# A change to a kernel

A Trainium2 kernel in raw Bass. Each change is traced through the code before it is run; then its result is given, and at the end why.

## The inputs

From the reference program:

~~~python
kernel_name = 'mk_recurrent_d1_jaxref_r8_b968c3'
_drawn_inputs = setup_inputs
def setup_inputs(seed: int=0):
    np.random.seed(seed)
    _w = jnp.asarray
    def _L0_attn_setup():
        import jax, jax.numpy as jnp
        import numpy as np
        H, P, N, DM = (32, 64, 64, 128)
        DI = H * P
        TH = H * (N // 2)
        DPROJ = 2 * DI + 2 * N + H + TH + H
        def _rms(x, w, eps=1e-05):
            return x * jax.lax.rsqrt(jnp.mean(x * x, -1, keepdims=True) + eps) * w
        key = jax.random.key(seed)
        ks = jax.random.split(key, 5)
        return {'u': jax.random.normal(ks[0], (2, 256, DM), jnp.float32), 'in_proj_w': jax.random.normal(ks[1], (DPROJ, DM), jnp.float32) * (1.0 / np.sqrt(DM)), 'dt_bias': jax.random.normal(ks[2], (H,), jnp.float32), 'A_log': jnp.log(jax.random.uniform(ks[3], (H,), jnp.float32, 1.0, 16.0)), 'D': jnp.ones((H,), jnp.float32), 'B_norm_w': jnp.ones((N,), jnp.float32), 'C_norm_w': jnp.ones((N,), jnp.float32), 'B_bias': jnp.ones((H, N), jnp.float32), 'C_bias': jnp.ones((H, N), jnp.float32), 'norm_w': jnp.ones((DI,), jnp.float32), 'out_proj_w': jax.random.normal(ks[4], (DM, DI), jnp.float32) * (1.0 / np.sqrt(DI))}
    _L0_attn_in = _L0_attn_setup()
    def _L0_ffn_setup():
        import jax, jax.numpy as jnp
        import numpy as np
        FP8_E4M3_MAX = 448.0
        def fake_quant_fp8(t):
            amax = jnp.max(jnp.abs(t))
            scale = FP8_E4M3_MAX / jnp.maximum(amax, 1e-12)
            q = (t * scale).astype(jnp.float8_e4m3fn).astype(jnp.float32)
            return q / scale
        key = jax.random.key(seed)
        k1, k2, k3 = jax.random.split(key, 3)
        d_in, d_out = (128, 128)
        x = jax.random.normal(k1, (4, 1024, d_in), dtype=jnp.float32)
        weight = jax.random.normal(k2, (d_out, d_in), dtype=jnp.float32) * (1.0 / np.sqrt(d_in))
        bias = jax.random.normal(k3, (d_out,), dtype=jnp.float32) * 0.01
        return {'x': x, 'weight': weight, 'bias': bias}
    _L0_ffn_in = _L0_ffn_setup()
    _d = {'L0_attn_u': _L0_attn_in['u'], 'L0_attn_in_proj_w': _L0_attn_in['in_proj_w'], 'L0_attn_dt_bias': _L0_attn_in['dt_bias'], 'L0_attn_A_log': _L0_attn_in['A_log'], 'L0_attn_D': _L0_attn_in['D'], 'L0_attn_B_norm_w': _L0_attn_in['B_norm_w'], 'L0_attn_C_norm_w': _L0_attn_in['C_norm_w'], 'L0_attn_B_bias': _L0_attn_in['B_bias'], 'L0_attn_C_bias': _L0_attn_in['C_bias'], 'L0_attn_norm_w': _L0_attn_in['norm_w'], 'L0_attn_out_proj_w': _L0_attn_in['out_proj_w'], 'L0_ffn_weight': _L0_ffn_in['weight'], 'L0_ffn_bias': _L0_ffn_in['bias']}
    _x0 = _d['L0_attn_u']
    _d['L0_attn_u'] = jax.random.normal(jax.random.fold_in(jax.random.key(seed), 1), (4, 1024, 128), dtype=_x0.dtype)
    del _x0
    return _d
def setup_inputs(seed=0):
    import zlib
    import numpy as np
    out = dict(_drawn_inputs(seed))
    spreads = {'L0_attn_D': (1.0, 0.6),
     'L0_attn_B_norm_w': (1.0, 0.6),
     'L0_attn_C_norm_w': (1.0, 0.6),
     'L0_attn_B_bias': (1.0, 0.6),
     'L0_attn_C_bias': (1.0, 0.6),
     'L0_attn_norm_w': (1.0, 0.2)}
    factors = {'L0_ffn_bias': 8.0}
    for name, (base, spread) in spreads.items():
        noise = np.random.default_rng([zlib.crc32(name.encode()), seed]).standard_normal(out[name].shape)
        drawn = base * np.exp(spread * noise) if base else spread * noise
        out[name] = jnp.asarray(drawn.astype(out[name].dtype))
    for name, factor in factors.items():
        out[name] = (out[name] * factor).astype(out[name].dtype)
    return out
~~~

## The kernel

This version passes the check below. Parts that the changes do not touch are left out, as marked.

~~~python
from contextlib import ExitStack
import concourse.bass as bass
from concourse import mybir
F32 = mybir.dt.float32
BF16 = mybir.dt.bfloat16
FP8 = mybir.dt.float8e4
ALU = mybir.AluOpType
ACT = mybir.ActivationFunctionType
AX = mybir.AxisListType
P = 128
H, HD, N, DM = 32, 64, 64, 128
DI = H * HD
BATCH, L = 4, 1024
TOK = BATCH * L
NC = TOK // P
CS = 4
ST = CS * P
NS = TOK // ST
NQ = H // 4
NP = H // 2
SPB = L // ST
EPS = 1e-5
PI = 3.14159274
TWO_PI = 6.283185
# ... lines 25 to 30 stand in the diff
def prepare(nc, K, dram, scratch, cum_stored):
    u, w_in, dt_bias, a_log, d_skip, b_norm, c_norm, b_bias, c_bias, norm_w, w_out, ffn_w, ffn_b = dram
    xn_d, tc_d, bc_d, cum_d = scratch
    with ExitStack() as ctx:
        def sb(name, shape, dt=F32):
            return ctx.enter_context(nc.sbuf_tensor(name, shape, dt))
        def sem(name):
            return ctx.enter_context(nc.semaphore(name))
        ps = [ctx.enter_context(nc.psum_tensor(f"a_ps{i}", [P, 512], F32)) for i in range(6)]
        ps_bf = [ctx.enter_context(nc.psum_tensor(f"a_psbf{i}", [P, 8, P], BF16)) for i in range(2)]
# ... lines 41 to 43 left out
        tcT = sb("a_tcT", [P, TOK])
# ... lines 45 to 61 left out
        wnc = sb("a_wnc", [P, 1])
# ... lines 63 to 68 stand in the diff
        consts = sem("a_consts")
# ... lines 70 to 79 left out
        pe_m = sem("a_pe_m")
# ... lines 81 to 86 stand in the diff
        ident = K["ident"]
        @block.sync
        def _(sp):
# ... lines 90 to 118 left out
            sp.wait_ge(v_m, 2)
            sp.dma_start(xn_d.rearrange("s p t -> p s t"), xnT[:].rearrange("p (s t) -> p s t", s=NS)).then_inc(stored, 16)
            sp.dma_start(tc_d.rearrange("s p t -> p s t"), tcT[:].rearrange("p (s t) -> p s t", s=NS)).then_inc(stored, 16)
            sp.wait_ge(v_m, 5)
# ... lines 123 to 130 stand in the diff
            n = [0]
            def link(ins):
                n[0] += 1
                ins.then_inc(pch, 1)
                pool.wait_ge(pch, n[0])
            link(nc.gpsimd.memset(ident[:], 0.0))
            link(nc.gpsimd.affine_select(out=ident[:], in_=ident[:], compare_op=ALU.not_equal, fill=1.0, base=0,
                                         pattern=[[-1, P]], channel_multiplier=1))
# ... lines 139 to 153 left out
            link(nc.gpsimd.affine_select(out=K["mask"][:].rearrange("p (c t) -> p c t", c=CS),
                                         in_=K["mask"][:].rearrange("p (c t) -> p c t", c=CS), compare_op=ALU.is_ge,
                                         fill=MASKED, base=0, pattern=[[0, CS], [1, P]], channel_multiplier=-1))
            link(nc.gpsimd.memset(sel[:], 0.0))
            for i in range(3):
                link(nc.gpsimd.affine_select(out=sel[:], in_=sel[:], compare_op=ALU.not_equal, fill=1.0,
                                             base=-32 * i, pattern=[[-1, H]], channel_multiplier=1))
            link(nc.gpsimd.tensor_copy(K["pick"][0:3 * H, :].rearrange("k (h d) -> k h d", d=P),
                                       bcast(sel[:].unsqueeze(2), [3 * H, H, P])))
            link(nc.gpsimd.memset(K["cols"][:, 0:1], PI / 2))
            link(nc.gpsimd.memset(K["cols"][:, 1:2], MAGIC))
            link(nc.gpsimd.memset(K["goes_on"][:], 1.0))
            for i in range(BATCH):
# ... lines 167 to 178 stand in the diff
        groups.append([stage2[:, 0:P], stage2[0:2 * H, 9 * P:10 * P], stage2[:, 10 * P:11 * P], prm[0:80, :]])
        for g in range(2):
            groups.append([stage2[:, (1 + 4 * g + i) * P:(2 + 4 * g + i) * P] for i in range(4)])
# ... lines 182 to 186 left out
        def _(pe):
# ... lines 188 to 247 left out
            for i in range(2):
                nc.tensor.matmul(ps[2 + i][:], mats[:, 0, :], s[2][:, 512 * i:512 * i + 512], start=True, stop=True)
                last = nc.tensor.matmul(ps[4 + i][:], ones[:, 0:P], s[2][:, 512 * i:512 * i + 512], start=True, stop=True)
            last.then_inc(pe_m, 1)
            pe.wait_ge(v_m, 7)
            for i in range(2):
                n = 512 - H * i
                nc.tensor.matmul(ps[i][:], mats[:, 1, :], s[1][:, 512 * i:512 * i + 512], start=True, stop=False)
                last = nc.tensor.matmul(ps[i][:, 0:n], mats[:, 2, :], s[1][:, 512 * i + H:512 * i + H + n], start=False, stop=True)
            last.then_inc(pe_m, 1)
            pe.wait_ge(v_m, 8)
            for g in range(4):
                if g >= 2:
# ... lines 261 to 266 stand in the diff
            if g < 8:
                return [copy(K["w_zx"][:, 512 * g:512 * g + 512], b[:])]
            if g == 8:
                return [copy(wbc[:], b[:, 0:P]), copy(wdl[:], b[:, P:P + 64]), copy(K["w_ffn"][:], b[:, 2 * P:3 * P]),
# ... lines 271 to 273 left out
        def _(dve):
            n = [0]
            def link(ins):
                n[0] += 1
                ins.then_inc(dch, 1)
                dve.wait_ge(dch, n[0])
# ... lines 280 to 392 left out
            link(nc.vector.tensor_scalar(K["dec"][:], s[2][:], -1.0, None, ALU.add))
            dve.sem_inc(for_act, 1)
            link(nc.vector.tensor_tensor(s[1][:], s[1][:], K["dec"][:], ALU.subtract))
            link(nc.vector.tensor_scalar(s[0][:], s[0][:], 0.0, None, ALU.max))
            link(nc.vector.tensor_scalar(s[3][:], s[3][:], 1.0, None, ALU.add))
            link(nc.vector.reciprocal(s[3][:], s[3][:]))
# ... lines 399 to 406 stand in the diff
            link(nc.vector.tensor_tensor(v3[2], v3[0], one_h(1), ALU.mult))
            dve.sem_inc(v_m, 1)
            dve.wait_ge(pe_m, 3)
# ... lines 410 to 413 left out
            link(nc.vector.tensor_tensor(v3[3], v3[3], bcast(cbb[:].unsqueeze(1), [P, NC, H]), ALU.add))
            dve.sem_inc(v_m, 1)
            dve.wait_ge(pe_m, 4)
            for i in range(2):
# ... lines 418 to 423 stand in the diff
                    q = slice(64 * j, 64 * j + 64)
                    link(nc.vector.tensor_copy(dt3[q, 16 * i:16 * i + 16, :],
                                               ps[4 + i][q, :].rearrange("p (c r j) -> p c r j", r=NP, j=2)[:, :, :, j]))
            c0 = s[0][:].rearrange("p (c h) -> p c h", h=H)
            for i in range(3):
                part = cum3[:, :, H * i:H * i + H]
                link(nc.vector.tensor_copy(part, c0))
# ... lines 431 to 440 stand in the diff
            for g in range(4):
                dve.wait_ge(pe_m, 6 + g)
                nc.vector.tensor_copy(K["cumT"][0:3 * H, 1024 * g:1024 * g + 1024],
                                      ps_bf[g % 2][0:3 * H].rearrange("p c t -> p (c t)")).then_inc(v_m, 1)
        @block.scalar
        def _(act):
            n = [0]
            def link(ins):
                n[0] += 1
                ins.then_inc(ach, 1)
                act.wait_ge(ach, n[0])
# ... lines 452 to 483 left out
            for g in range(1, 8, 2):
                act.wait_ge(w_t, NG + 20 + g + 1)
                nc.scalar.activation(tmp[:, 512 * g:512 * g + 512], ps[g % 4][:], ACT.Copy, scale=wnc[:, 0:1]).then_inc(w_a, 1)
            act.wait_ge(for_act, 3)
            link(nc.scalar.activation(rowb[:, H:2 * H], rowb[:, H:2 * H], ACT.Exp))
            link(nc.scalar.activation(s[3][:].rearrange("p (c h) -> p c h", h=H),
# ... lines 490 to 500 stand in the diff
    with ExitStack() as ctx:
        def sb(name, shape, dt=F32):
            return ctx.enter_context(nc.sbuf_tensor(name, shape, dt))
        def sem(name):
            return ctx.enter_context(nc.semaphore(name))
        def bank(name):
            return ctx.enter_context(nc.psum_tensor(name, [P, 512], F32))
        R = [bank("r0"), bank("r1")]
# ... lines 509 to 511 left out
        Yp = [bank("y0"), bank("y1")]
# ... lines 513 to 519 left out
        tri = sb("tri", [P, 3, ST])
        trig = sb("trig", [P, 2, 2, ST])
        part = sb("part", [P, 4, ST])
# ... lines 523 to 535 stand in the diff
        tc_loaded, xn_loaded, bc_loaded = sem("tc_loaded"), sem("xn_loaded"), sem("bc_loaded")
        cum_loaded = sem("cum_loaded")
        dup = [sem("dup0"), sem("dup1")]
        u_ready, bt_ready, x_ready, eb_ready = sem("u_ready"), sem("bt_ready"), sem("x_ready"), sem("eb_ready")
        st_ready, z_ready, out_ready, ssq_ready = sem("st_ready"), sem("z_ready"), sem("out_ready"), sem("ssq_ready")
        d_ready, s_ready, y_ready = sem("d_ready"), sem("s_ready"), sem("y_ready")
        e_ready, m_ready = sem("e_ready"), sem("m_ready")
        rounded, turned, absd = sem("rounded"), sem("turned"), sem("absd")
# ... lines 544 to 551 stand in the diff
        mags_done = sem("mags_done")
        block = ctx.enter_context(nc.Block())
        def at(per, t, k):
            return t * per + max(k, 0) + 1
        def live(t, q):
            return t * NQ + q < NS * NQ
        T1, T2, T3, T4, T8 = NQ, 2 * NQ, 3 * NQ, 4 * NQ, 8 * NQ
# ... lines 559 to 565 stand in the diff
                    sp.dma_start(bcs[64 * j:64 * j + 64, t % 2, 0:4:2, :], src).then_inc(bc_loaded, 16)
# ... lines 567 to 577 left out
                                         tri[32 * h:32 * h + 32, d:3:2 - d, :]).then_inc(dup[p], 16)
# ... lines 579 to 585 stand in the diff
            for t in range(NS):
                more = t + 1 < NS
                for q in range(NQ):
                    if q == 1 and more:
                        sp.wait_ge(part_ready, at(T8, t, 0))
# ... lines 591 to 598 left out
                    if q == NQ - 1 and more:
                        sp.wait_ge(d_ready, at(T4, t, T4))
                        load_cum(t + 1)
                    if live(t, q + 2):
# ... lines 603 to 609 stand in the diff
        @block.tensor
        def _(pe):
            for s in (u_ready, bt_ready, x_ready, eb_ready, st_ready, z_ready, out_ready, ssq_ready, d_ready, s_ready, y_ready):
                pe.sem_inc(s, 1)
# ... lines 614 to 616 left out
            def x_by_token(t, q, i):
                for c in range(2):
                    last = nc.tensor.matmul(R[i][:, 256 * c:256 * c + 256], xns[:, (t + q // NQ) % 2, (2 * i + c) * P:(2 * i + c + 1) * P],
# ... lines 620 to 629 left out
                nc.tensor.matmul(Dp[:], K["ident_bf"][:], K["mask"][:], start=True, stop=False, skip_group_check=True)
                nc.tensor.matmul(Dp[:], K["pick"][:, head * P:head * P + P], K["cumT"][:, tt * ST:tt * ST + ST],
                                 start=False, stop=True, skip_group_check=True).then_inc(d_ready, 1)
# ... lines 633 to 636 left out
                nc.tensor.matmul(Dp[:], K["pick"][0:3 * H, first:first + P],
                                 K["cumT"][0:3 * H, t * ST:t * ST + ST], start=True, stop=True).then_inc(eb_ready, 1)
# ... lines 639 to 648 left out
            def project(t, q, chunks):
                if q == 0 and chunks[0] == 0:
                    pe.wait_ge(acc_done, at(1, t, 0))
                    nc.tensor.matmul(Op[:], K["zeros_bf"][:], K["mask"][:], start=True, stop=False, skip_group_check=True)
                pe.wait_ge(yt_ready, at(T2, t, 2 * q + 2))
                for c in chunks:
                    k = slice(c * P, c * P + P)
                    for p in range(2):
                        last = nc.tensor.matmul(Op[:, k], yT[:, p, k], K["w_o"][:, (2 * q + p) * P:(2 * q + p + 1) * P],
# ... lines 658 to 666 left out
            pe.wait_ge(turned, at(T1, 0, 2))
            for i in range(2):
# ... lines 669 to 677 stand in the diff
            for t in range(NS):
                for q in range(NQ):
                    par = q % 2
                    tn = t if q < NQ - 1 else t + 1
# ... lines 682 to 686 left out
                    if q == 0:
                        pe.wait_ge(ssq_taken, at(1, t, 0))
                    pe.wait_ge(bw_ready, at(T2, t, 2 * q + 2))
                    for c in range(CS):
                        for p in range(2):
# ... lines 692 to 698 stand in the diff
                    scores(t, q, 1)
                    exponents(t, q, t, 3)
                    if live(t, q + 1):
# ... lines 702 to 710 left out
                    pe.wait_ge(hch, at(9 * NQ, t, 9 * q + 9))
                    if live(t, q + 1):
                        x_by_token(t, q + 1, 1)
                    if q > 0:
# ... lines 715 to 727 stand in the diff
                        for c in range(CS):
# ... lines 729 to 735 stand in the diff
                            for j in range(2):
                                rows = slice(64 * j, 64 * j + 64)
                                last = nc.tensor.matmul(Yp[p][rows, k], hs[rows, c, p, :], ce[rows, p, k],
# ... lines 739 to 742 left out
                    pe.wait_ge(rot_ready, at(T4, t, 4 * q + 8))
                    for p in range(2):
# ... lines 745 to 751 stand in the diff
                project(t, NQ - 1, range(CS))
                pe.wait_ge(sqa_ready, at(T2, t, T2))
                pe.wait_ge(e_ready, at(T4, t, T4 + 2 if live(t, NQ) else T4))
                for c in range(CS):
                    last = nc.tensor.matmul(Dp[:, c:c + 1], sqa[:, c * P:c * P + P], K["ones"][:, 0:1],
                                            start=True, stop=True)
# ... lines 758 to 780 stand in the diff
                if w == 0 and f == 0:
                    dve.wait_ge(dup[p], t * (DUP * NQ) + DUP * (q + 1))
                    if q % NQ == 0 and p == 0:
                        dve.wait_ge(bc_loaded, (t + (q // NQ + 1)) * BC_LOADS)
# ... lines 785 to 797 left out
            def scores(t, q, h):
                dve.wait_ge(e_ready, at(T4, t, 4 * q + h + 1))
                dve.wait_ge(s_ready, at(T4, t, 4 * q + h + 1))
                dve.wait_ge(y_ready, at(T2, t, 2 * q - 1 + h // 2))
# ... lines 802 to 809 stand in the diff
                        rotation(0, 0, p, w, f)
# ... lines 811 to 813 left out
            for t in range(NS):
                def state(t, q, c):
                    dve.wait_ge(hch, at(9 * NQ, t, 9 * q + 1 + 2 * c))
                    for p in range(2):
                        dst = hs[:, c + 1, p, :] if c < CS - 1 else K["carry"][:, 2 * q + p, :]
# ... lines 819 to 821 left out
                for q in range(NQ):
# ... lines 823 to 825 left out
                    nc.vector.tensor_scalar(hs[:, 0, :, :], K["carry"][:, 2 * q:2 * q + 2, :], K["goes_on"][:, t:t + 1],
                                            None, ALU.mult).then_inc(hch, 1)
# ... lines 828 to 838 left out
                    state(t, q, 2)
# ... lines 840 to 848 stand in the diff
                        rotation(t, q + 1, 1, 0, 1)
# ... lines 850 to 864 stand in the diff
                        dve.wait_ge(xn_loaded, (t + 1) * 16)
                        for i, op in enumerate((ALU.max, ALU.min)):
                            nc.vector.tensor_reduce(K["mags"][:, t * 2 + i:t * 2 + i + 1], xns[:, t % 2, :], AX.X, op).then_inc(mags_done, 1)
                    if live(t, q + 1):
                        scores(t, q + 1, 0)
# ... lines 870 to 876 stand in the diff
                act.wait_ge(sin_ready, at(T3, t, 3 * q))
                nc.scalar.activation(rnd[:], R[0][:], ACT.Identity, bias=K["cols"][:, 1:2]).then_inc(rounded, 1)
            def sines(t, q, first=False):
                act.wait_ge(turned, at(T1, t, q + 1))
# ... lines 881 to 886 left out
                act.wait_ge(absd, at(T1, t, q + 1))
                act.wait_ge(part_ready, at(T8, t, 8 * q))
                nc.scalar.activation(tri[:, 2, :], rnd[:], ACT.Sin, scale=-TWO_PI, bias=K["cols"][:, 0:1]).then_inc(sin_ready, 1)
            def decays(t, q, h):
# ... lines 891 to 896 stand in the diff
                nc.scalar.activation(sq[:, p, :], yT[:, p, :], ACT.Square).then_inc(sq_ready, 1)
# ... lines 898 to 903 stand in the diff
            for t in range(NS):
                for q in range(NQ):
                    if live(t, q + 2):
# ... lines 907 to 920 stand in the diff
                    if live(t, q + 1):
# ... lines 922 to 926 left out
                nc.scalar.copy(K["s_acc"][:, t * ST:t * ST + ST], Op[:]).then_inc(acc_done, 1)
                act.wait_ge(ssq_ready, at(1, t, 1))
# ... lines 929 to 935 stand in the diff
                    pool.wait_ge(part_ready, at(T8, t, 8 * q + 4 * p + 2 * w + 2))
# ... lines 937 to 956 stand in the diff
                        pool.wait_ge(sq_ready, at(T2, t, 2))
                        nc.gpsimd.tensor_tensor(sqa[:], sq[:, 0, :], sq[:, 1, :], ALU.add).then_inc(sqa_ready, 1)
                        pool.wait_ge(sqa_ready, at(T2, t, 1))
                        pool.sem_inc(sqa_ready, 1)
# ... lines 961 to 965 left out
def finish(nc, K, u, xn_d, out):
    with ExitStack() as ctx:
        def sb(name, shape, dt=F32):
            return ctx.enter_context(nc.sbuf_tensor(name, shape, dt))
        def sem(name):
            return ctx.enter_context(nc.semaphore(name))
        ps = [ctx.enter_context(nc.psum_tensor(f"f_ps{i}", [P, 512], F32)) for i in range(2)]
# ... lines 973 to 983 left out
        th = sb("f_th", [P, 2, ST])
# ... lines 985 to 1051 left out
        def _(dve):
            n = [0]
            def link(ins):
# ... lines 1055 to 1061 stand in the diff
            link(nc.vector.tensor_tensor(mx[:, 0, :], mx[:, 0, :], mx[:, 1, :], ALU.max))
            link(nc.vector.tensor_reduce(am[:, 0:1], mx[:, 0, 0:NS], AX.X, ALU.max))
            link(nc.vector.tensor_copy(am[:, 1:2], mx[:, 0, NS:NS + 1]))
            dve.sem_inc(am_ready, 1)
# ... lines 1066 to 1077 left out
            link(nc.vector.reciprocal(r[:, 2, :], r[:, 1, :]))
            link(nc.vector.tensor_tensor(r[:, 3, :], r[:, 2, :], r[:, 2, :], ALU.mult))
# ... lines 1080 to 1086 stand in the diff
                link(nc.vector.tensor_scalar(small[:, 0:m], x, 24576.0, -24576.0, ALU.add, ALU.add))
                link(nc.vector.scalar_tensor_tensor(out=small[:, 0:m], in0=half[:, 0:m], scalar=-2.0, in1=small[:, 0:m],
                                                    op0=ALU.mult, op1=ALU.add))
# ... lines 1090 to 1121 left out
        def _(pool):
            pool.wait_ge(scales_done, 2)
            for t in range(NS + 1):
# ... lines 1125 to 1127 left out
                    nc.gpsimd.tensor_tensor(v4(sr[:, t % 2, :]), v4(K["s_acc"][:, t * ST:(t + 1) * ST]),
                                            bcast(r[:, 2, t * CS:(t + 1) * CS].unsqueeze(2), [P, CS, P]), ALU.mult).then_inc(sr_done, 1)
                if t >= 1:
# ... lines 1131 to 1134 left out
                        pool.wait_ge(stored[i], 16 * ((t - 1) // 2))
# ... lines 1136 to 1149 stand in the diff
        units(nc, K, scratch, cum_stored)
        finish(nc, K, dram[0], scratch[0], out)
NAMES = ["u", "in_proj_w", "dt_bias", "A_log", "D", "B_norm_w", "C_norm_w", "B_bias", "C_bias", "norm_w", "out_proj_w"]
def kernel(**inputs):
# ... lines 1154 to 1158 left out
    for name in ["L0_attn_" + n for n in NAMES] + ["L0_ffn_weight", "L0_ffn_bias"]:
        a = np.ascontiguousarray(inputs[name])
        arrays["in_" + name] = a
        dram.append(nc.dram_tensor("in_" + name, a.shape, mybir.dt.from_np(a.dtype), kind="ExternalInput").ap())
# ... lines 1163 to 1165 left out
~~~

## The check

Each version is built for the chip and then run in the instruction-level simulator with its race detector on. The run must end, and the outputs must be finite and agree with the reference within bounds. A version can fail by a data race, a semaphore race, a deadlock, NaN or inf, wrong values, a read of memory that it has not written, or a refusal by the build. The simulator fills memory that was never written with NaN and refuses most reads of bytes that still belong to an earlier tile.

## Change 1, to the kernel above

~~~diff
--- before.py
+++ after.py
@@ -25,6 +25,9 @@
 TURN = 0.15915494309189535
 MAGIC = 12582912.0
 MASKED = -1.0e30
+TINY = 1.0e-30
+OWN = 3 * H
+OWN_END = OWN + 2 * 3 * CS
 FP8_MAX = 448.0
 def bcast(ap, shape):
     return ap.to_broadcast(shape)
@@ -63,6 +66,10 @@
         s = [sb(f"a_s{i}", [P, NC * H]) for i in range(4)]
         dl = sb("a_dl", [P, NC * 2 * H])
         cum3 = sb("a_cum3", [P, NC, 3 * H], BF16)
+        kk = sb("a_kk", [P, NC * H])
+        lk3 = tcT[:, NC * N:NC * N + NC * 3 * H // 2].bitcast(BF16).rearrange("p (c r) -> p c r", c=NC)
+        lkT = sb("a_lkT", [3 * H, TOK], BF16)
+        own = sb("a_own", [OWN_END, ST], BF16)
         u_loaded = [sem(f"a_u_loaded{i}") for i in range(BATCH)]
         zx_loaded, rest_loaded, wo_loaded, prm_loaded = sem("a_zx"), sem("a_rest"), sem("a_wo"), sem("a_prm")
         ident_ready = sem("a_ident_ready")
@@ -81,6 +88,7 @@
         v_m = sem("a_v_m")
         for_act = sem("a_for_act")
         a_m = sem("a_a_m")
+        kk_ready, lk_cast, lk_left, lk_out, dec_exp = sem("a_kk_ready"), sem("a_lk_cast"), sem("a_lk_left"), sem("a_lk_out"), sem("a_dec_exp")
         block = ctx.enter_context(nc.Block())
         zx_nat = tmp[:].rearrange("p (a m) -> p a m", a=NC)
         wo_nat = tcT[:, 0:DI]
@@ -123,8 +131,12 @@
             sp.dma_start(bc_d.rearrange("s p t -> p s t"), tmp[:].rearrange("p (s t) -> p s t", s=NS)).then_inc(stored, 16)
             sp.wait_ge(v_m, 12)
             for i in range(3):
-                sp.dma_start(cum_d.rearrange("t c i h s -> i h (t c) s")[i],
+                sp.dma_start(cum_d[0].rearrange("t c i h s -> i h (t c) s")[i],
                              K["cumT"][H * i:H * i + H, :].rearrange("h (x s) -> h x s", s=P)).then_inc(cum_stored, 16)
+            sp.wait_ge(lk_out, 4)
+            for i in range(3):
+                sp.dma_start(cum_d[1].rearrange("t c i h s -> i h (t c) s")[i],
+                             lkT[H * i:H * i + H, :].rearrange("h (x s) -> h x s", s=P)).then_inc(cum_stored, 16)
             sp.wait_ge(stored, 48)
         @block.gpsimd
         def _(pool):
@@ -167,12 +179,25 @@
                 link(nc.gpsimd.memset(K["goes_on"][:, SPB * i:SPB * i + 1], 0.0))
             link(nc.gpsimd.memset(K["carry"][:], 0.0))
             pool.sem_inc(consts, 1)
-            own = K["cumT"][3 * H:3 * H + 3 * CS, :]
-            own4 = own.rearrange("r (t c s) -> r t c s", t=NS, c=CS)
-            link(nc.gpsimd.memset(own, -1.0))
-            for base, mult in ((0, 1), (2, -1)):
-                link(nc.gpsimd.affine_select(out=own4, in_=own4, compare_op=ALU.is_ge, fill=0.0, base=base,
-                                             pattern=[[0, NS], [-3 * mult, CS], [0, P]], channel_multiplier=mult))
+            def own_chunk(rows, first):
+                v = rows.rearrange("r (c s) -> r c s", c=CS)
+                for base, mult in ((-first, 1), (first + 2, -1)):
+                    link(nc.gpsimd.affine_select(out=v, in_=v, compare_op=ALU.is_ge, fill=0.0, base=base,
+                                                 pattern=[[-3 * mult, CS], [0, P]], channel_multiplier=mult))
+            link(nc.gpsimd.memset(own[OWN:OWN_END, :], 1.0))
+            own_chunk(own[OWN:OWN_END, :], 3 * CS)
+            link(nc.gpsimd.memset(own[OWN:OWN + 3 * CS, :], -1.0))
+            own_chunk(own[OWN:OWN + 3 * CS, :], 0)
+            link(nc.gpsimd.tensor_copy(K["cumT"][OWN:OWN_END, :].rearrange("r (t x) -> r t x", t=NS),
+                                       bcast(own[OWN:OWN_END, :].unsqueeze(1), [OWN_END - OWN, NS, ST])))
+            lk3v = lk3.rearrange("p c (i h) -> p c i h", i=3)
+            left = s[2][:].rearrange("p (c h) -> p c h", h=H)
+            for i in range(2):
+                pool.wait_ge(lk_cast, i + 1)
+                nc.gpsimd.tensor_tensor(left, left, lk3v[:, :, i, :], ALU.subtract).then_inc(lk_left, 1)
+            pool.wait_ge(dec_exp, 1)
+            pool.wait_ge(kk_ready, 1)
+            link(nc.gpsimd.tensor_tensor(K["dec"][:], K["dec"][:], kk[:], ALU.mult))
         groups = []
         for g in range(8):
             groups.append([zx_nat[:, 4 * g + i, :] for i in range(4)])
@@ -261,6 +286,15 @@
                     pe.wait_ge(v_m, 7 + g)
                 for i in range(8):
                     last = nc.tensor.transpose(ps_bf[g % 2][0:3 * H, i, :], cum3[:, 8 * g + i, :], K["ident_bf"][:])
+                last.then_inc(pe_m, 1)
+            pe.wait_ge(lk_cast, 3)
+            for g in range(4):
+                if g < 2:
+                    pe.wait_ge(v_m, 11 + g)
+                else:
+                    pe.wait_ge(lk_out, g - 1)
+                for i in range(8):
+                    last = nc.tensor.transpose(ps_bf[g % 2][0:3 * H, i, :], lk3[:, 8 * g + i, :], K["ident_bf"][:])
                 last.then_inc(pe_m, 1)
         def weight_out(g, copy):
             b = ps[g % 4]
@@ -399,8 +433,8 @@
             dve.wait_ge(a_m, 4)
             link(nc.vector.tensor_tensor(s[1][:], s[1][:], s[2][:], ALU.mult))
             link(nc.vector.tensor_tensor(s[0][:], s[0][:], s[1][:], ALU.add))
-            link(nc.vector.tensor_tensor(s[0][:], s[0][:], K["kk"][:], ALU.add))
-            link(nc.vector.tensor_tensor(K["kk"][:], s[3][:], s[0][:], ALU.mult))
+            link(nc.vector.tensor_tensor(s[0][:], s[0][:], kk[:], ALU.add))
+            link(nc.vector.tensor_tensor(kk[:], s[3][:], s[0][:], ALU.mult))
             link(nc.vector.tensor_scalar(s[1][:], s[3][:], -1.0, 1.0, ALU.mult, ALU.add))
             link(nc.vector.tensor_tensor(s[1][:], s[1][:], s[0][:], ALU.mult))
             link(nc.vector.tensor_scalar(rowb[:, H:2 * H], rowb[:, H:2 * H], -1.0, None, ALU.mult))
@@ -418,6 +452,12 @@
                 a, b = 512 * i, 512 * i + 512
                 link(nc.vector.tensor_copy(s[0][:, a:b], ps[2 + i][:]))
                 link(nc.vector.tensor_tensor(K["dec"][:, a:b], ps[4 + i][:], s[0][:, a:b], ALU.subtract))
+            dve.wait_ge(pe_m, 5)
+            for i in range(2):
+                a, b = 512 * i, 512 * i + 512
+                link(nc.vector.tensor_tensor(kk[:, a:b], kk[:, a:b], ps[i][:], ALU.add))
+            link(nc.vector.tensor_scalar(s[1][:], kk[:], TINY, None, ALU.max))
+            dve.sem_inc(kk_ready, 1)
             dt3 = K["dtot"][:].rearrange("p (c r) -> p c r", r=NP)
             for i in range(2):
                 for j in range(2):
@@ -431,10 +471,8 @@
                 if i < 2:
                     link(nc.vector.tensor_tensor(c0, c0, part, ALU.subtract))
             dve.sem_inc(v_m, 1)
-            dve.wait_ge(pe_m, 5)
             for i in range(2):
                 a, b = 512 * i, 512 * i + 512
-                link(nc.vector.tensor_tensor(K["kk"][:, a:b], K["kk"][:, a:b], ps[i][:], ALU.add))
                 link(nc.vector.tensor_tensor(s[3][:, a:b], s[3][:, a:b], ps[i][:], ALU.mult))
             cc3 = K["cc"][:].rearrange("p (c h) -> p c h", h=H)
             link(nc.vector.tensor_tensor(cc3, one_h(2), v3[3], ALU.subtract))
@@ -490,11 +528,21 @@
                                       dl[:].rearrange("p (c k) -> p c k", k=2 * H)[:, :, H:2 * H], ACT.Exp, scale=-1.0))
             nc.scalar.activation(s[1][:], s[1][:], ACT.Exp).then_inc(a_m, 1)
             act.wait_ge(for_act, 4)
-            link(nc.scalar.activation(K["kk"][:], s[2][:], ACT.Ln))
+            link(nc.scalar.activation(kk[:], s[2][:], ACT.Ln))
             act.wait_ge(for_act, 5)
-            nc.scalar.activation(s[2][:], K["kk"][:], ACT.Exp, scale=-1.0).then_inc(a_m, 1)
+            nc.scalar.activation(s[2][:], kk[:], ACT.Exp, scale=-1.0).then_inc(a_m, 1)
+            act.wait_ge(kk_ready, 1)
+            link(nc.scalar.activation(s[2][:], s[1][:], ACT.Ln))
+            for i in range(3):
+                if i > 0:
+                    act.wait_ge(lk_left, i)
+                nc.scalar.copy(lk3[:, :, H * i:H * i + H], s[2][:].rearrange("p (c h) -> p c h", h=H)).then_inc(lk_cast, 1)
+            for g in range(4):
+                act.wait_ge(pe_m, 10 + g)
+                nc.scalar.copy(lkT[:, 1024 * g:1024 * g + 1024],
+                               ps_bf[g % 2][0:3 * H].rearrange("p c t -> p (c t)")).then_inc(lk_out, 1)
             act.wait_ge(v_m, 8)
-            link(nc.scalar.activation(K["dec"][:], K["dec"][:], ACT.Exp))
+            nc.scalar.activation(K["dec"][:], K["dec"][:], ACT.Exp).then_inc(dec_exp, 1)
             link(nc.scalar.activation(K["dtot"][:], K["dtot"][:], ACT.Exp))
 def units(nc, K, scratch, cum_stored):
     xn_d, tc_d, bc_d, cum_d = scratch
@@ -523,13 +571,13 @@
         rot = sb("rot", [P, 2, 2, 2, ST])
         eb = sb("eb", [P, 2, ST])
         ce = sb("ce", [P, 2, ST])
-        xk = sb("xk", [P, 2, CS, 4 * HD])
+        xr = sb("xr", [P, 2, CS, 4 * HD])
         xc = sb("xc", [P, 2, CS, 4 * HD])
         E = sb("E", [P, 2, ST])
         M = sb("M", [P, 4, ST])
         bw = sb("bw", [P, 2, CS, P])
         hs = sb("hs", [P, CS, 2, HD])
-        th = sb("th", [P, 2, ST])
+        sz = sb("sz", [P, 2, ST])
         yT = sb("yT", [P, 2, ST])
         sq = sb("sq", [P, 2, ST])
         sqa = sb("sqa", [P, ST])
@@ -544,8 +592,8 @@
         sin_ready = sem("sin_ready")
         part_ready, rot_ready = sem("part_ready"), sem("rot_ready")
         ebs_ready, ce_ready = sem("ebs_ready"), sem("ce_ready")
-        xk_ready, bw_ready = sem("xk_ready"), sem("bw_ready")
-        th_ready, sz_ready, yt_ready, sq_ready = sem("th_ready"), sem("sz_ready"), sem("yt_ready"), sem("sq_ready")
+        xr_ready, xc_ready, bw_ready = sem("xr_ready"), sem("xc_ready"), sem("bw_ready")
+        sz_ready, yt_ready, sq_ready = sem("sz_ready"), sem("yt_ready"), sem("sq_ready")
         sqa_ready = sem("sqa_ready")
         hch = sem("hch")
         acc_done, ssq_taken = sem("acc_done"), sem("ssq_taken")
@@ -559,7 +607,9 @@
         @block.sync
         def _(sp):
             def load_cum(t):
-                sp.dma_start(K["pick"][3 * H:3 * (H + CS), :], cum_d[t].rearrange("c i h s -> (c i) (h s)")).then_inc(cum_loaded, 16)
+                for a in range(2):
+                    rows = slice(OWN + 3 * CS * a, OWN + 3 * CS * (a + 1))
+                    sp.dma_start(K["pick"][rows, :], cum_d[a, t].rearrange("c i h s -> (c i) (h s)")).then_inc(cum_loaded, 16)
             def load_bc(t):
                 src = bc_d[t].rearrange("(i n) t -> n i t", i=2)
                 for j in range(2):
@@ -579,7 +629,7 @@
             sp.dma_start(tcs[:, 0, :], tc_d[0]).then_inc(tc_loaded, 16)
             sp.dma_start(xns[:, 0, :], xn_d[0]).then_inc(xn_loaded, 16)
             load_bc(0)
-            sp.wait_ge(cum_stored, 48)
+            sp.wait_ge(cum_stored, 96)
             load_cum(0)
             spread(0, 0)
             spread(0, 1)
@@ -603,7 +653,7 @@
                         spread(t, q + 2)
             sp.wait_ge(tc_loaded, 16 * NS)
             sp.wait_ge(xn_loaded, 16 * NS)
-            sp.wait_ge(cum_loaded, 16 * NS)
+            sp.wait_ge(cum_loaded, 32 * NS)
             sp.wait_ge(bc_loaded, BC_LOADS * NS)
             for p in range(2):
                 sp.wait_ge(dup[p], DUP * NS * NQ)
@@ -669,9 +719,9 @@
                 x_by_token(0, 0, i)
             pe.wait_ge(rot_ready, at(T4, 0, 4))
             for p in range(2):
-                pe.wait_ge(xk_ready, at(T2, 0, p + 1))
+                pe.wait_ge(xr_ready, at(T2, 0, p + 1))
                 b_by_token(0, p)
-            pe.wait_ge(cum_loaded, 16)
+            pe.wait_ge(cum_loaded, 32)
             exponents(0, 0, 0, 0)
             scores(0, 0, 0)
             exponents(0, 0, 0, 1)
@@ -692,7 +742,7 @@
                             for j in range(2):
                                 last = nc.tensor.matmul(R[1][64 * j:64 * j + 64, (2 * c + p) * 64:(2 * c + p) * 64 + 64],
                                                         bw[:, p, c, 64 * j:64 * j + 64],
-                                                        xk[:, par, c, (2 * p + j) * 64:(2 * p + j) * 64 + 64],
+                                                        xr[:, par, c, (2 * p + j) * 64:(2 * p + j) * 64 + 64],
                                                         start=True, stop=True)
                     last.then_inc(st_ready, 1)
                     exponents(t, q, t, 2)
@@ -715,13 +765,14 @@
                         project(t, q - 1, (2, 3))
                     for p in range(2):
                         if live(t, q + 1):
-                            pe.wait_ge(xk_ready, at(T2, t, 2 * q + 2 + p + 1))
+                            pe.wait_ge(xr_ready, at(T2, t, 2 * q + 2 + p + 1))
                         w = K["w_zx"][:, (2 * q + p) * P:(2 * q + p + 1) * P]
                         nc.tensor.matmul(R[p][:], w, xns[:, t % 2, :], start=True, stop=True).then_inc(z_ready, 1)
                     for p in range(2):
                         pe.wait_ge(m_ready, at(T4, t, 4 * q + 2 * p + 2))
                         pe.wait_ge(ce_ready, at(T2, t, 2 * q + p + 1))
                         pe.wait_ge(yt_ready, at(T2, t, 2 * q - 1 + p))
+                        pe.wait_ge(xc_ready, at(T2, t, 2 * q + 2))
                         for c in range(CS):
                             nc.tensor.matmul(Yp[p][:, c * P:c * P + P], xc[:, par, c, 128 * p:128 * p + 128], K["ident"][:],
                                              start=c == 0, stop=False, is_transpose=True, skip_group_check=True)
@@ -729,7 +780,7 @@
                             k = slice(c * P, c * P + P)
                             for j in range(2):
                                 nc.tensor.matmul(Yp[p][64 * j:64 * j + 64, k],
-                                                 xk[:, par, c, (2 * p + j) * 64:(2 * p + j) * 64 + 64], M[:, 2 * p + j, k],
+                                                 xr[:, par, c, (2 * p + j) * 64:(2 * p + j) * 64 + 64], M[:, 2 * p + j, k],
                                                  start=False, stop=False, skip_group_check=True)
                         for c in range(CS):
                             k = slice(c * P, c * P + P)
@@ -745,7 +796,7 @@
                         pe.wait_ge(sz_ready, at(T2, t, 2 * q + p + 1))
                         b_by_token(q + 1, p)
                     if q == NQ - 1:
-                        pe.wait_ge(cum_loaded, (t + 2) * 16)
+                        pe.wait_ge(cum_loaded, (t + 2) * 32)
                     exponents(t, q + 1, tn, 0)
                     scores(t, q + 1, 0)
                     exponents(t, q + 1, tn, 1)
@@ -758,23 +809,13 @@
                 last.then_inc(ssq_ready, 1)
         @block.vector
         def _(dve):
-            for s in (turned, bw_ready, m_ready, xk_ready, hch, part_ready, sz_ready, yt_ready, mags_done):
+            for s in (turned, bw_ready, m_ready, hch, part_ready, yt_ready, mags_done):
                 dve.sem_inc(s, 1)
             def angles(t, q):
                 dve.wait_ge(rounded, at(T1, t, q + 1))
                 dve.wait_ge(sin_ready, at(T3, t, 3 * q))
                 nc.vector.scalar_tensor_tensor(out=ang[:], in0=rnd[:], scalar=MAGIC, in1=R[0][:],
                                                op0=ALU.subtract, op1=ALU.subtract).then_inc(turned, 1)
-            def x_scaled(t, q, tt, i):
-                dve.wait_ge(x_ready, at(T2, t, 2 * q + i + 1))
-                dve.wait_ge(y_ready, at(T2, t, 2 * q - 2))
-                for dst, f in ((xk, "kk"), (xc, "cc")):
-                    v = K[f][:, tt * (CS * H) + 2 * i * H:tt * (CS * H) + 2 * i * H + 2 * H].rearrange("p (c h) -> p c h", h=H)
-                    v = v[:, :, 4 * (q % NQ):4 * (q % NQ) + 4].unsqueeze(3)
-                    last = nc.vector.tensor_tensor(dst[:, q % 2, 2 * i:2 * i + 2, :].rearrange("p c (h d) -> p c h d", h=4),
-                                                   R[i][:].rearrange("p (c h d) -> p c h d", c=2, h=4),
-                                                   bcast(v, [P, 2, 4, HD]), ALU.mult)
-                last.then_inc(xk_ready, 1)
             def rotation(t, q, p, w, f):
                 pair = (q % NQ) * 2 + p
                 col = K["prmT"][:, 16 * (1 + 2 * w + f) + pair:16 * (1 + 2 * w + f) + pair + 1]
@@ -802,8 +843,6 @@
                 nc.vector.tensor_tensor(M[:, h, :], Sp[h % 2][:], E[:, h % 2, :], ALU.mult).then_inc(m_ready, 1)
             angles(0, 0)
             angles(0, 1)
-            x_scaled(0, 0, 0, 0)
-            x_scaled(0, 0, 0, 1)
             for p in range(2):
                 for w in range(2):
                     for f in range(2):
@@ -840,9 +879,6 @@
                     if live(t, q + 1):
                         rotation(t, q + 1, 0, 1, 1)
                     state(t, q, 3)
-                    if live(t, q + 1):
-                        x_scaled(t, q + 1, tn, 0)
-                        x_scaled(t, q + 1, tn, 1)
                     scores(t, q, 3)
                     if live(t, q + 1):
                         rotation(t, q + 1, 1, 0, 0)
@@ -850,15 +886,11 @@
                         rotation(t, q + 1, 1, 1, 0)
                         rotation(t, q + 1, 1, 1, 1)
                     for p in range(2):
-                        dve.wait_ge(th_ready, at(T2, t, 2 * q + p + 1))
-                        nc.vector.scalar_tensor_tensor(out=th[:, p, :], in0=th[:, p, :], scalar=1.0, in1=R[p][:],
-                                                       op0=ALU.add, op1=ALU.mult).then_inc(sz_ready, 1)
-                    for p in range(2):
                         dve.wait_ge(sz_ready, at(T2, t, 2 * q + p + 1))
                         dve.wait_ge(y_ready, at(T2, t, 2 * q + p + 1))
                         dve.wait_ge(out_ready, at(T1, t, q))
                         dve.wait_ge(sq_ready, at(T2, t, 2 * q))
-                        nc.vector.tensor_tensor(yT[:, p, :], Yp[p][:], th[:, p, :], ALU.mult).then_inc(yt_ready, 1)
+                        nc.vector.tensor_tensor(yT[:, p, :], Yp[p][:], sz[:, p, :], ALU.mult).then_inc(yt_ready, 1)
                     if live(t, q + 1):
                         b_decayed(t, q + 1, tn)
                     if q == 2:
@@ -870,7 +902,7 @@
                         scores(t, q + 1, 1)
         @block.scalar
         def _(act):
-            for s in (rounded, sin_ready, absd, e_ready, ebs_ready, th_ready, sq_ready, acc_done, ssq_taken):
+            for s in (rounded, sin_ready, absd, xr_ready, e_ready, ebs_ready, sz_ready, sq_ready, acc_done, ssq_taken):
                 act.sem_inc(s, 1)
             def rounding(t, q):
                 act.wait_ge(u_ready, at(T1, t, q + 1))
@@ -891,6 +923,10 @@
                 act.wait_ge(d_ready, at(T4, t, 4 * q + h + 1))
                 act.wait_ge(m_ready, at(T4, t, 4 * q + h - 1))
                 nc.scalar.activation(E[:, h % 2, :], Dp[:], ACT.Exp).then_inc(e_ready, 1)
+            def x_taken(t, q, i):
+                act.wait_ge(x_ready, at(T2, t, 2 * q + i + 1))
+                act.wait_ge(y_ready, at(T2, t, 2 * q - 2))
+                nc.scalar.copy(xr[:, q % 2, 2 * i:2 * i + 2, :].rearrange("p c m -> p (c m)"), R[i][:]).then_inc(xr_ready, 1)
             def squares(t, q, p):
                 act.wait_ge(yt_ready, at(T2, t, 2 * q + p + 1))
                 act.wait_ge(sqa_ready, at(T2, t, 2 * q - 1 + p))
@@ -898,6 +934,8 @@
             rounding(0, 0)
             sines(0, 0, first=True)
             rounding(0, 1)
+            x_taken(0, 0, 0)
+            x_taken(0, 0, 1)
             sines(0, 1)
             decays(0, 0, 0)
             decays(0, 0, 1)
@@ -907,14 +945,18 @@
                         rounding(t, q + 2)
                     decays(t, q, 2)
                     decays(t, q, 3)
+                    if live(t, q + 1):
+                        x_taken(t, q + 1, 0)
                     for p in range(2):
                         act.wait_ge(eb_ready, at(T2, t, 2 * q + p + 1))
                         act.wait_ge(ce_ready, at(T2, t, 2 * q - 1 + p))
                         nc.scalar.activation(eb[:, p, :], Dp[:], ACT.Exp).then_inc(ebs_ready, 1)
+                    if live(t, q + 1):
+                        x_taken(t, q + 1, 1)
                     for p in range(2):
                         act.wait_ge(z_ready, at(T2, t, 2 * q + p + 1))
                         act.wait_ge(yt_ready, at(T2, t, 2 * q - 1 + p))
-                        nc.scalar.activation(th[:, p, :], R[p][:], ACT.Tanh, scale=0.5).then_inc(th_ready, 1)
+                        nc.scalar.activation(sz[:, p, :], R[p][:], ACT.Silu).then_inc(sz_ready, 1)
                     if live(t, q + 2):
                         sines(t, q + 2)
                     squares(t, q, 0)
@@ -929,7 +971,7 @@
                 nc.scalar.copy(K["ssq"][:, t * CS:t * CS + CS], Dp[:, 0:CS]).then_inc(ssq_taken, 1)
         @block.gpsimd
         def _(pool):
-            for s in (rot_ready, ce_ready, sqa_ready):
+            for s in (rot_ready, xc_ready, ce_ready, sqa_ready):
                 pool.sem_inc(s, 1)
             def sums(t, q, p):
                 for w in range(2):
@@ -937,20 +979,34 @@
                     pool.wait_ge(y_ready, at(T2, t, 2 * q - 2))
                     nc.gpsimd.tensor_tensor(rot[:, q % 2, p, w, :], part[:, 2 * w, :], part[:, 2 * w + 1, :],
                                             ALU.add).then_inc(rot_ready, 1)
-            def c_decayed(t, q):
-                for p in range(2):
-                    pool.wait_ge(ebs_ready, at(T2, t, 2 * q + p + 1))
-                    pool.wait_ge(rot_ready, at(T4, t, 4 * q + 4))
-                    pool.wait_ge(y_ready, at(T2, t, 2 * q - 1 + p))
-                    nc.gpsimd.tensor_tensor(ce[:, p, :], rot[:, q % 2, p, 1, :], eb[:, p, :], ALU.mult).then_inc(ce_ready, 1)
+            def c_decayed(t, q, p):
+                pool.wait_ge(ebs_ready, at(T2, t, 2 * q + p + 1))
+                pool.wait_ge(rot_ready, at(T4, t, 4 * q + 4))
+                pool.wait_ge(y_ready, at(T2, t, 2 * q - 1 + p))
+                nc.gpsimd.tensor_tensor(ce[:, p, :], rot[:, q % 2, p, 1, :], eb[:, p, :], ALU.mult).then_inc(ce_ready, 1)
+            def x_scaled(t, q, tt, i):
+                pool.wait_ge(xr_ready, at(T2, t, 2 * q + i + 1))
+                pool.wait_ge(y_ready, at(T2, t, 2 * q - 2))
+                v = K["cc"][:, tt * (CS * H) + 2 * i * H:tt * (CS * H) + 2 * i * H + 2 * H].rearrange("p (c h) -> p c h", h=H)
+                v = v[:, :, 4 * (q % NQ):4 * (q % NQ) + 4].unsqueeze(3)
+                nc.gpsimd.tensor_tensor(xc[:, q % 2, 2 * i:2 * i + 2, :].rearrange("p c (h d) -> p c h d", h=4),
+                                        xr[:, q % 2, 2 * i:2 * i + 2, :].rearrange("p c (h d) -> p c h d", h=4),
+                                        bcast(v, [P, 2, 4, HD]), ALU.mult).then_inc(xc_ready, 1)
             sums(0, 0, 0)
             sums(0, 0, 1)
+            x_scaled(0, 0, 0, 0)
+            x_scaled(0, 0, 0, 1)
             for t in range(NS):
                 pool.wait_ge(ssq_ready, at(1, t, 0))
                 for q in range(NQ):
+                    tn = t if q < NQ - 1 else t + 1
                     if live(t, q + 1):
                         sums(t, q + 1, 0)
-                    c_decayed(t, q)
+                        x_scaled(t, q + 1, tn, 0)
+                    c_decayed(t, q, 0)
+                    if live(t, q + 1):
+                        x_scaled(t, q + 1, tn, 1)
+                    c_decayed(t, q, 1)
                     if live(t, q + 1):
                         sums(t, q + 1, 1)
                     if q == 0:
@@ -1055,7 +1111,7 @@
                 n[0] += 1
                 ins.then_inc(chain, 1)
                 dve.wait_ge(chain, n[0])
-            link(nc.vector.tensor_scalar(r[:, 0, :], K["ssq"][:], 0.25 / DI, EPS, ALU.mult, ALU.add))
+            link(nc.vector.tensor_scalar(r[:, 0, :], K["ssq"][:], 1.0 / DI, EPS, ALU.mult, ALU.add))
             dve.sem_inc(for_act, 1)
             mx = K["mags"][:].rearrange("p (t i) -> p i t", i=2)
             link(nc.vector.tensor_scalar(mx[:, 1, :], mx[:, 1, :], -1.0, None, ALU.mult))
@@ -1080,7 +1136,7 @@
             link(nc.vector.tensor_tensor(r[:, 3, :], r[:, 3, :], r[:, 0, :], ALU.mult))
             link(nc.vector.tensor_scalar(r[:, 3, :], r[:, 3, :], -0.5, 1.5, ALU.mult, ALU.add))
             link(nc.vector.tensor_tensor(r[:, 2, :], r[:, 2, :], r[:, 3, :], ALU.mult))
-            link(nc.vector.tensor_scalar(r[:, 2, :], r[:, 2, :], 0.25, None, ALU.mult))
+            link(nc.vector.tensor_scalar(r[:, 2, :], r[:, 2, :], 0.5, None, ALU.mult))
             dve.sem_inc(scales_done, 1)
             def quantise(dst, x, mg, m):
                 link(nc.vector.tensor_scalar(half[:, 0:m], x, 0.5, None, ALU.mult, saturate=False))
@@ -1136,14 +1192,14 @@
                     nc.gpsimd.tensor_tensor(o[:, i, :], sr[:, i, :], xin[:, (t - 1) % AHEAD, :], ALU.add).then_inc(o_ready, 1)
 def program(nc, dram, out):
     scratch = [nc.dram_tensor(n, [NS, P, ST], F32, kind="Internal").ap() for n in ("xn_t", "tc_t", "bc_t")]
-    scratch.append(nc.dram_tensor("cum_parts", [NS, CS, 3, H, P], BF16, kind="Internal").ap())
+    scratch.append(nc.dram_tensor("cum_parts", [2, NS, CS, 3, H, P], BF16, kind="Internal").ap())
     with ExitStack() as ctx:
         shapes = dict(ident=[P, P], ones=[P, P], w_zx=[P, 2 * DI], w_th=[P, H * 32], w_o=[P, DI], w_ffn=[P, P], prmT=[P, 80],
-                      cols=[P, 2], goes_on=[P, NS], carry=[P, NP, HD], s_acc=[P, TOK], kk=[P, NC * H], cc=[P, NC * H],
+                      cols=[P, 2], goes_on=[P, NS], carry=[P, NP, HD], s_acc=[P, TOK], cc=[P, NC * H],
                       dec=[P, NC * H], dtot=[P, NC * NP], ssq=[P, NC], mags=[P, 2 * NS + 2], d_ffnb=[P, P])
         K = {n: ctx.enter_context(nc.sbuf_tensor("k_" + n, s, F32)) for n, s in shapes.items()}
-        for n, s in dict(ident_bf=[P, P], zeros_bf=[P, P], mask=[P, ST], pick=[3 * (H + CS), H * P],
-                          cumT=[3 * (H + CS), TOK]).items():
+        for n, s in dict(ident_bf=[P, P], zeros_bf=[P, P], mask=[P, ST], pick=[OWN_END, H * P],
+                          cumT=[OWN_END, TOK]).items():
             K[n] = ctx.enter_context(nc.sbuf_tensor("k_" + n, s, BF16))
         cum_stored = ctx.enter_context(nc.semaphore("cum_stored"))
         prepare(nc, K, dram, scratch, cum_stored)
~~~

### Trace

1. Hunks in order.
- Constants: TINY, OWN = 96, OWN_END = 96 + 24 = 120.
- `prepare` buffers: kk becomes local, lk3 aliases tcT, lkT and own are new; five semaphores are added.
- SP: stores to `cum_d[0]` and `cum_d[1]`.
- Pool: own rows, log remainders, `dec *= kk`.
- PE: four more transpose groups in ps_bf.
- DVE: the kk sum moves up; s[1] = max(kk, TINY).
- ACT: Ln, three casts, four copies out, dec_exp.
- `units`: xk becomes xr (ACT copy), xc moves to Pool, th becomes sz (Silu). load_cum issues two DMAs, so cum_loaded counts double to 32; the cum_stored wait doubles to 96 with the stores to `cum_d[1]`.
- `finish`: 0.25/DI becomes 1/DI, 0.25 becomes 0.5. `program`: shapes.

2. Own rows. `own_chunk(own[96:120], 12)` keeps row r where -12+r-3c >= 0 and 14-r+3c >= 0, so rows 12+3c to 14+3c hold 1 for chunk c. Rows 0 to 11 become 0, then memset sets them to -1 and the second call keeps 3c to 3c+2. load_cum puts (c i) at 96+3c+i and 108+3c+i. Chunk c therefore gets -cum[s] + ln kk[s] on row s. Chunk 3 uses rows 105 to 107 and 117 to 119, inside 120. All start partitions are 96, and every step is linked. The one-hot rows 0:96 still add cum[t].

3. Does the algebra hold? E was exp(cum_t - cum_s) and x was multiplied by kk. Now E carries kk and xr is raw. The state product used bw (with dec) times xk; `dec *= kk` restores the factor. TINY gives ln about -69, finite, and the masked entries stay at -1e30. Three bf16 parts keep the logarithm close to fp32. xc is still x times cc. Consistent.

4. Gate scale. The old th held (tanh(z/2)+1)z = 2 silu(z), so ssq was 4 times larger and needed 0.25/DI; now 1/DI. The output doubled likewise, so 0.25 becomes 0.5. Both match. Silu is in the function list of the Trainium skill's ScalarE page.

5. DVE reorder. PE gives pe_m 4 after the s[2] products, and pe_m 5 after v_m 7, which DVE posts before `dve.wait_ge(pe_m, 4)`. The earlier wait for 5 thus has no cycle. s[1] is overwritten after pe_m 5, when its matmuls are complete. ps[0:2] are read again for s[3] with no printed writer between. ACT overwrites s[2] after kk_ready, which follows pe_m 4.

6. Log chain. ACT cast 0 gives lk_cast 1, Pool subtracts for lk_left 1, then cast 1 and lk_left 2, then cast 2. Pool's second subtraction waits for lk_cast 2, which follows its own first increment. kk_ready and dec_exp both precede the Pool product. The mixed bf16/fp32 operands are in SBUF.

7. ps_bf reuse. cumT groups 0 to 3 give pe_m 6 to 9 and v_m 9 to 12. New group 0 reuses bank 0 after v_m 11 (old group 2), group 1 after v_m 12. Groups 2 and 3 wait for lk_out 1 and 2. ACT waits for pe_m 10+g. No two engines share a bank without one of these waits between them, and DVE never waits for ACT's late Exp.

8. lk3 occupies fp32 columns 2048 to 3584 of tcT, beyond wo_nat. The tcT store to tc_d is issued at v_m 2; is it complete before ACT's cast? The printed `stored` wait stands only at the end of SP. Lines 90 to 118 and 280 to 392, which may hold another wait for that store, are left out; this stays open. The offset NC * N suggests that a lower part of tcT is already reused there, which would need such a wait.

9. lkT is local, yet SP ends `prepare` with `wait_ge(stored, 48)` and no cum_stored wait. Can `units` overwrite it while the DMA reads? SP waits for cum_stored 96 before load_cum(0), and PE waits for cum_loaded 32 before the first exponent. E, M, hs, sz and yT are all written behind that; xr, xc, rot and bw can be written before it. lkT is allocated behind tcT, s (16 KiB), dl, cum3 and kk, plus large staging. An estimate puts it some 117 to 125 KiB into the local area, where units' sq and sqa lie. Neither is early. The exact offset depends on left-out allocations, so this is a possible race, not a shown one.

10. Space: lkT adds 8192 B and own 1024 B in `prepare`; kk only moves. The full sum cannot be formed; the visible parts leave room.

11. Cum loads. Each t posts 32. PE needs 32 at the start and (t+2)*32 at q = 7. load_cum(t+1) follows d_ready 32t+33, which is all exponents of t. For t = 7 no further load exists; the final wait is 256 = 32*8. A partial pair cannot satisfy a wait.

12. xr and xc. For q = 0, ACT posts xr_ready 2 and 3 and PE waits for 2 and 3. In a middle trip q = 3, x_taken(4, i) waits for y_ready at index 6, which is the end of q = 2, the last PE reader of that parity. Is Pool's read of xr for q = 2 finished too? PE's `xc_ready` wait at 2q+2 precedes that y. It is. xc itself is rewritten only after the same y_ready.

13. R banks. z for q overwrites R[p] after xr_ready of q+1, and b_by_token waits for sz_ready. x_by_token(q+1, 1) waits for hch 9q+9. At q = 7 of the last t all live() guards drop both sides.

14. Cycles. ACT runs decays 2 and 3, x_taken 0, both eb, x_taken 1, Silu. A cycle needs PE to put both eb products before x_by_token 0; lines 702 to 710 are left out, though the printed `if live(t, q + 1)` right after exponent 3 suits the x product. x_taken 1 comes after both ebs, so PE's hch wait does not close a ring. Pool finishes sums(q+1, 0) first, so the DVE rotations for p = 1 can proceed; x_scaled 1 then needs only ACT's copy, and c_decayed 1 feeds y. sums(q+1, 1) serves the rot wait after y.

15. sz[p] is rewritten after yt_ready of q-1, its last reader. Priming moves with the producers: xr and sz to ACT, xc to Pool.

16. Weighing: arithmetic, counts and ring order close. The riskiest new access is the unawaited DMA read of lkT across the end of `prepare`; the writers likely over it sit behind `pe.wait_ge(cum_loaded, 32)`. The tcT alias comes next. A pass is the forecast, with a data race as the main alternative.

Verdict before the run: it passes the check (chance of passing: 64 in 100).

### Result

The version passed the check.

## Why change 1 passed

A near version deadlocked:

~~~text
DeadlockException: Deadlock detected!
simulate(): machine quiescent with 10 timeline(s) still parked — deadlock:
  Core 0: DVE waits for PL, PL waits for ACT, ACT waits for DVE.
  Core 0: DVE is stuck at I-10656 (TensorScalarPtr, kernel.py:828): rot_ready (Sem155) is 1 and must be >= 2. PL I-17896 (TensorTensor, kernel.py:980) would add 1, but comes 5 instructions after I-17889, where PL is stuck; 255 more instructions would add to it.
[cut]
~~~

From that version to this one:

~~~diff
--- before.py
+++ after.py
@@ -935,7 +935,7 @@
             sines(0, 0, first=True)
             rounding(0, 1)
-            sines(0, 1)
             x_taken(0, 0, 0)
             x_taken(0, 0, 1)
+            sines(0, 1)
             decays(0, 0, 0)
             decays(0, 0, 1)
@@ -993,8 +993,8 @@
                                         xr[:, q % 2, 2 * i:2 * i + 2, :].rearrange("p c (h d) -> p c h d", h=4),
                                         bcast(v, [P, 2, 4, HD]), ALU.mult).then_inc(xc_ready, 1)
+            sums(0, 0, 0)
+            sums(0, 0, 1)
             x_scaled(0, 0, 0, 0)
             x_scaled(0, 0, 0, 1)
-            sums(0, 0, 0)
-            sums(0, 0, 1)
             for t in range(NS):
                 pool.wait_ge(ssq_ready, at(1, t, 0))
~~~

The start-up order is what the near version broke. `part` is reused, so the DVE rotations need Pool's `sums` to raise `rot_ready`. ACT's `sines(0, 1)` holds `act.wait_ge(part_ready, at(T8, t, 8 * q))`, which is 9: the priming 1 plus all eight rotations of unit 0. Pool's `x_scaled(0, 0, 0, 0)` needs `xr_ready` at 2, which only ACT's `x_taken(0, 0, 0)` gives.

The near version put `sines(0, 1)` before `x_taken` and `x_scaled` before `sums`. Pool therefore sat at `x_scaled`, `rot_ready` stayed at its priming 1 ("is 1 and must be >= 2"), DVE stopped in a rotation, and ACT, likely at that `part_ready` wait, never reached the copy. That matches "DVE waits for PL, PL waits for ACT, ACT waits for DVE".

Here both orders are turned. `sums(0, 0, 0)` waits only for DVE's `part_ready` and a primed `y_ready`. `x_taken(0, 0, 0)` waits for `x_ready` at 2, and PE's start of that product waits for `turned` at 3, which DVE's two `angles` calls raise before any rotation. By the printed code either swap alone opens this ring; that is not run. The rule is each engine's in-order waits in the code, confirmed by the message.

The trace in hindsight. The forecast was right. No step, however, decided the start-up ring: step 14 followed only the loop, so the order of `sines(0, 1)`, `x_taken`, `sums` and `x_scaled` ahead of it was never tested, and step 16's "ring order close" covers less than it says. Step 14 also leaned on left-out PE lines. Step 8 left the `tcT` store open on left-out waits, and step 9 guessed the place of `lkT`. The pass shows that the detector reported no race in either in this build; it does not show which line orders them, and settles nothing about the chip.

To carry over. When work moves from one in-order engine to two others, trace the prologue as well as the loop: write each engine's first calls in order with their semaphore values, and check that no call placed ahead of a producer waits on a buffer which that producer's consumers free only behind their own wait for that producer.
